# A change to a kernel

A Trainium2 kernel in Tile for eight cores. Each change is traced through the code before it is run; then its result is given, and at the end why.

## The inputs

From the reference program:

~~~python
kernel_name = 'mk_adaln_d1_jaxref_r4_e501ff'
_drawn_inputs = setup_float32
def setup_float32(seed: int=0):
    np.random.seed(seed)
    _w = jnp.asarray
    def _L0_attn_setup():
        import jax, jax.numpy as jnp
        import numpy as np
        N_HEAD = 16
        key = jax.random.key(0)
        k1, k2, k3 = jax.random.split(key, 3)
        B, T, C = (4, 512, 512)
        x = jax.random.normal(k1, (B, T, C), dtype=jnp.float32)
        W_attn = jax.random.normal(k2, (3 * C, C), dtype=jnp.float32) * 0.02
        W_proj = jax.random.normal(k3, (C, C), dtype=jnp.float32) * 0.02
        return {'x': x, 'W_attn': W_attn, 'W_proj': W_proj}
    _L0_attn_in = _L0_attn_setup()
    def _L0_ffn_setup():
        import jax, jax.numpy as jnp
        import numpy as np
        B, P = (32, 64)
        DIMS = [512, 1024, 1024, 512]
        key = jax.random.key(0)
        ks = jax.random.split(key, 7)
        def lin(k, fan_out, fan_in):
            s = 1.0 / np.sqrt(fan_in)
            return jax.random.uniform(k, (fan_out, fan_in), jnp.float32, -s, s)
        return {'classifier_input': jax.random.normal(ks[0], (B, P, DIMS[0]), jnp.float32), 'W1': lin(ks[1], DIMS[1], DIMS[0]), 'b1': jax.random.uniform(ks[2], (DIMS[1],), jnp.float32, -0.02, 0.02), 'W2': lin(ks[3], DIMS[2], DIMS[1]), 'b2': jax.random.uniform(ks[4], (DIMS[2],), jnp.float32, -0.02, 0.02), 'W3': lin(ks[5], DIMS[3], DIMS[2]), 'b3': jax.random.uniform(ks[6], (DIMS[3],), jnp.float32, -0.02, 0.02)}
    _L0_ffn_in = _L0_ffn_setup()
    _L0_c = _w((lambda *s: np.random.randn(*s).astype(np.float32) * 0.05)(8, 512))
    _L0_wmod = _w((lambda *s: np.random.randn(*s).astype(np.float32) * 0.05)(512, 6 * 512) * 512 ** (-0.5))
    _d = {'L0_attn_x': _L0_attn_in['x'], 'L0_attn_W_attn': _L0_attn_in['W_attn'], 'L0_attn_W_proj': _L0_attn_in['W_proj'], 'L0_ffn_W1': _L0_ffn_in['W1'], 'L0_ffn_b1': _L0_ffn_in['b1'], 'L0_ffn_W2': _L0_ffn_in['W2'], 'L0_ffn_b2': _L0_ffn_in['b2'], 'L0_ffn_W3': _L0_ffn_in['W3'], 'L0_ffn_b3': _L0_ffn_in['b3'], 'L0_c': _L0_c, 'L0_wmod': _L0_wmod}
    _x0 = _d['L0_attn_x']
    _d['L0_attn_x'] = jax.random.normal(jax.random.fold_in(jax.random.key(0), 1), (8, 512, 512), dtype=_x0.dtype)
    del _x0
    return _d
def setup_float32(seed=0):
    import zlib
    import numpy as np
    out = dict(_drawn_inputs(seed))
    spreads = {}
    factors = {'L0_attn_W_attn': 8.0,
     'L0_attn_W_proj': 8.0,
     'L0_ffn_W1': 10.56,
     'L0_ffn_b1': 64.0,
     'L0_ffn_b2': 64.0,
     'L0_ffn_b3': 63.723,
     'L0_ffn_W2': 2.973}
    for name, (base, spread) in spreads.items():
        noise = np.random.default_rng([zlib.crc32(name.encode()), seed]).standard_normal(out[name].shape)
        drawn = base * np.exp(spread * noise) if base else spread * noise
        out[name] = jnp.asarray(drawn.astype(out[name].dtype))
    for name, factor in factors.items():
        out[name] = (out[name] * factor).astype(out[name].dtype)
    return out
def setup_inputs():
    return {k: jnp.asarray(v).astype(jnp.bfloat16) for k, v in setup_float32(0).items()}
~~~

## The kernel

This version passes the check below. Lines that stand in the diff are not repeated here, as marked.

~~~python
import concourse.bass as bass
import concourse.tile as tile
from concourse import mybir
from concourse.libnrt import PhysicalAddress, TRN2_NUM_CORES_PER_NODE
from concourse.replica_groups import (
    get_dma_mask_from_physical,
    logical_to_physical_core_id,
)
F32 = mybir.dt.float32
BF16 = mybir.dt.bfloat16
ALU = mybir.AluOpType
ACT = mybir.ActivationFunctionType
AX = mybir.AxisListType
ENG = mybir.EngineType
P = 128
# ... lines 16 to 28 stand in the diff
def input_shard_spec():
    return {
        "L0_attn_x": (BATCH, None, None),
# ... lines 32 to 90 stand in the diff
    phys0 = logical_to_physical_core_id(mine - rank, node)
    me = logical_to_physical_core_id(mine, node)
    target = PhysicalAddress.from_phys(phys0, node_id=node)
    mask = get_dma_mask_from_physical(me, phys0)
    return rank, target.pnc, target.rid, mask
def kernel(tc, ins, outs):
    nc = tc.nc
    x = ins["L0_attn_x"][0]
    c = ins["L0_c"]
    wat, wpr = ins["L0_attn_W_attn"], ins["L0_attn_W_proj"]
    w1, w2, w3 = ins["L0_ffn_W1"], ins["L0_ffn_W2"], ins["L0_ffn_W3"]
    b1, b2, b3 = ins["L0_ffn_b1"], ins["L0_ffn_b2"], ins["L0_ffn_b3"]
    wmod = ins["L0_wmod"]
    out = outs[0]
    V, S, G, T = nc.vector, nc.scalar, nc.gpsimd, nc.tensor
    from contextlib import ExitStack
# ... lines 107 to 114 stand in the diff
        S.dma_start(out=c_sb[:], in_=c[0, :].rearrange("(k p) -> p k", p=P))
        for i in range(4):
            nc.sync.dma_start(out=x_sb[:, i, :], in_=x[i * P:(i + 1) * P, :])
        wm = cp.tile([P, 4, 3072], BF16, name="wm")
        wmr = wmod.rearrange("(k p) j -> p k j", p=P)
        for j in (0, 512):
            nc.sync.dma_start(out=wm[:, :, j:j + 512], in_=wmr[:, :, j:j + 512])
        waT = cp.tile([P, 4, 1536], BF16, name="waT")
        wpT = cp.tile([P, 4, 512], BF16, name="wpT")
        w1T = cp.tile([P, 4, 1024], BF16, name="w1T")
        w2T = cp.tile([P, 8, 1024], BF16, name="w2T")
        w3T = cp.tile([P, 8, 512], BF16, name="w3T")
        for f0, f1 in ((0, 256), (512, 768), (1024, 1536), (256, 512), (768, 1024)):
            nc.sync.dma_start_transpose(out=waT[:, :, f0:f1], in_=wat[f0:f1, :])
        b_sb = cp.tile([20, P], BF16, name="b_sb")
        nc.sync.dma_start(out=b_sb[0:8, :], in_=b1.rearrange("(k p) -> k p", p=P))
        nc.sync.dma_start(out=b_sb[8:16, :], in_=b2.rearrange("(k p) -> k p", p=P))
        nc.sync.dma_start(out=b_sb[16:20, :], in_=b3.rearrange("(k p) -> k p", p=P))
        nc.sync.dma_start(out=wm[:, :, 1024:3072], in_=wmr[:, :, 1024:3072])
        nc.sync.dma_start_transpose(out=wpT[:], in_=wpr[:, :])
        for f in range(2):
            nc.sync.dma_start_transpose(
                out=w1T[:, :, f * 512:(f + 1) * 512], in_=w1[f * 512:(f + 1) * 512, :])
        for f in range(4):
            nc.sync.dma_start_transpose(
                out=w2T[:, :, f * 256:(f + 1) * 256], in_=w2[f * 256:(f + 1) * 256, :])
        for f in range(2):
            nc.sync.dma_start_transpose(
                out=w3T[:, :, f * 256:(f + 1) * 256], in_=w3[f * 256:(f + 1) * 256, :])
        ident = cp.tile([P, P], BF16, name="ident")
        G.memset(ident[:], 0.0)
        G.affine_select(out=ident[:], in_=ident[:], compare_op=ALU.not_equal, fill=1.0,
# ... lines 147 to 153 stand in the diff
        V.memset(eps[:], 1e-5)
        one = cp.tile([P, 1], F32, name="one")
        V.memset(one[:], 1.0)
        mhalf = cp.tile([P, 4], F32, name="mhalf")
# ... lines 158 to 168 stand in the diff
        S.activation(ca[:], ca[:], ACT.Ln, bias=one[:])
        th = wk.tile([P, 4], F32, name="th")
        V.scalar_tensor_tensor(out=th[:], in0=c_sb[:], scalar=0.0, in1=ca[:], op0=ALU.min, op1=ALU.subtract)
        S.activation(th[:], th[:], ACT.Exp)
        V.tensor_tensor(out=th[:], in0=th[:], in1=c_sb[:], op=ALU.mult)
        sc = cp.tile([P, 3, 4], BF16, name="sc")
        for q in range(3):
            V.tensor_copy(out=sc[:, q, :], in_=th[:])
            if q < 2:
# ... lines 178 to 184 stand in the diff
                             rhs=sc[:, :, k], start=(k == 0), stop=(k == 3))
            V.tensor_reduce(out=md[:, j0:j1], in_=mp[:], axis=AX.X, op=ALU.add)
        def layernorm(src, dst, w):
            n = len(src)
            st = wk.tile([P, n, 6], F32, name="st" + w)
            mv = wk.tile([P, n, 2], F32, name="mv" + w)
            for k in range(n):
                V.bn_stats(out=st[:, k, :], in_=src[k])
                V.bn_aggr(out=mv[:, k, :], in_=st[:, k, :])
            rs = wk.tile([P, n], F32, name="rs" + w)
            S.activation(rs[:], mv[:, :, 1], ACT.Ln, bias=eps[:])
            S.activation(rs[:], rs[:], ACT.Exp, scale=-0.5)
            for k in range(n):
                V.tensor_scalar(out=dst[k], in0=src[k], scalar1=mv[:, k, 0:1], scalar2=rs[:, k:k + 1],
                                op0=ALU.subtract, op1=ALU.mult)
        xn = cp.tile([P, 4, 512], BF16, name="xn")
        for i in (0, 2):
            layernorm([x_sb[:, i, :], x_sb[:, i + 1, :]], [xn[:, i, :], xn[:, i + 1, :]], "1")
        mod_cols(0, 8)
# ... lines 204 to 210 stand in the diff
                S.activation(h1T[:, ct, :], tp[:], ACT.Identity, bias=md[:, ct:ct + 1], scale=md[:, 4 + ct:5 + ct])
            else:
                V.tensor_scalar(out=h1T[:, ct, :], in0=tp[:], scalar1=md[:, 4 + ct:5 + ct],
                                scalar2=md[:, ct:ct + 1], op0=ALU.mult, op1=ALU.add)
        cm = cp.tile([P, 2, 544], BF16, name="cm")
        lN, lT = (cm[:, k, 0:512].rearrange("p (b q) -> p b q", b=4) for k in (0, 1))
        rN, rT = cm[:, 0, 512:544], cm[:, 1, 512:544]
        h = slice(0, 32)
        G.memset(cm[h], 0.0)
        G.affine_select(out=lN[h], in_=lN[h], compare_op=ALU.not_equal, fill=1.0,
                        base=-1, pattern=[[32, 4], [-1, P]], channel_multiplier=1)
        G.affine_select(out=lN[0:1], in_=lN[0:1], compare_op=ALU.is_ge, fill=1.0,
                        base=0, pattern=[[-32, 4], [1, P]], channel_multiplier=0)
        G.affine_select(out=rN[h], in_=rN[h], compare_op=ALU.is_gt, fill=-1e30,
                        base=0, pattern=[[-1, 32]], channel_multiplier=1)
        G.affine_select(out=lT[h], in_=lT[h], compare_op=ALU.not_equal, fill=1.0,
                        base=0, pattern=[[32, 4], [-1, P]], channel_multiplier=1)
        G.memset(lT[0:1], 0.0)
        G.affine_select(out=lT[0:1], in_=lT[0:1], compare_op=ALU.is_gt, fill=1.0,
                        base=32, pattern=[[32, 4], [-1, P]], channel_multiplier=0)
        G.affine_select(out=rT[h], in_=rT[h], compare_op=ALU.is_ge, fill=-1e30,
                        base=0, pattern=[[1, 32]], channel_multiplier=-1)
        G.memset(rT[0:1], -1e30)
        for r in range(1, 4):
            G.tensor_copy(out=cm[32 * r:32 * r + 32], in_=cm[h])
        sel4 = cp.tile([P, 4], BF16, name="sel4")
        G.memset(sel4[:], 0.0)
        for r in range(4):
            G.affine_select(out=sel4[:], in_=sel4[:], compare_op=ALU.not_equal, fill=-1.0,
                            base=-32 * r, pattern=[[-1, 4]], channel_multiplier=1)
        sel = cp.tile([P, 4, P], BF16, name="sel")
        G.tensor_copy(out=sel[:], in_=sel4[:, :, None].to_broadcast([P, 4, P]))
# ... lines 243 to 250 stand in the diff
            def run(eng):
                if eng == "ACT":
                    S.activation(dst, src[0], ACT.Copy)
                else:
                    V.tensor_copy(out=dst, in_=src[0])
            return run
        def by_row(eng, dst, src, scale):
            if eng == "ACT":
                S.activation(dst, src, ACT.Copy, scale=scale)
            else:
                V.tensor_scalar(out=dst, in0=src, scalar1=scale, scalar2=None, op0=ALU.mult)
        EVAC = {"ACT": 0.5, "DVE": 0.62}
        def qk(g, prio):
            out = []
# ... lines 265 to 286 stand in the diff
        gate = cp.tile([P, 12], F32, name="gate")
        def folds(prio):
            reduced = []
# ... lines 290 to 310 stand in the diff
                sg = wk.tile([P, 2, 4], F32, name="sg")
                V.tensor_scalar(out=ab[:], in0=md2, scalar1=-1.0, scalar2=0.25, op0=ALU.mult, op1=ALU.max)
                V.tensor_scalar(out=sg[:], in0=md2, scalar1=0.0, scalar2=2.0, op0=ALU.is_ge, op1=ALU.mult)
                V.tensor_tensor(out=ab[:], in0=ab[:], in1=md2, op=ALU.max)
                V.tensor_scalar(out=md[:, 16:20], in0=md[:, 16:20], scalar1=1.0, scalar2=None, op0=ALU.add)
                V.scalar_tensor_tensor(out=gate[:, 0:8].rearrange("p (a b) -> p a b", b=4), in0=sg[:], scalar=-1.0,
                                       in1=ab[:], op0=ALU.add, op1=ALU.mult)
                V.tensor_tensor(out=gate[:, 8:12], in0=gate[:, 4:8], in1=bT[:, 16:20], op=ALU.mult)
            gt = add("gates", prio, {"DVE": 0.85}, gates, reduced + [bt])
            rows = []
            for q in range(3):
                dgs, gp = [], []
                def diag(eng, q=q, dgs=dgs):
                    for ct in range(4):
                        dg = wk.tile([P, P], BF16, name="dg", bufs=12)
# ... lines 326 to 359 stand in the diff
            sq, mp, mT, sk, PT = {}, [], [], [], []
# ... lines 361 to 367 stand in the diff
                            k0 = i * P + 32 * b
                            T.matmul(sq[r][:, :, k0:k0 + 32], lhsT=lN[pr, b, :], rhs=rN[pr, None, :].to_broadcast([32, ng, 32]),
                                     start=(b == 0), stop=False, skip_group_check=True)
                    for gi in range(ng):
                        for r in rs:
                            pr = slice(32 * r, 32 * r + 32)
                            T.matmul(sq[r][:, gi, :], lhsT=QT[pr, g0 + gi, i * P:n * P], rhs=KT[pr, g0 + gi, 0:n * P],
# ... lines 375 to 398 stand in the diff
                        T.matmul(sk[r][:, :, i, 32 * b:32 * b + 32], lhsT=lT[pr, b, :],
                                 rhs=rT[pr, None, :].to_broadcast([32, ng, 32]),
                                 start=(b == 0), stop=False, skip_group_check=True)
                for gi in range(ng):
                    for j in range(n):
                        for r in range(4):
                            pr = slice(32 * r, 32 * r + 32)
                            T.matmul(sk[r][:, gi, j, :], lhsT=KT[pr, g0 + gi, j * P:(j + 1) * P],
                                     rhs=QT[pr, g0 + gi, i * P:n * P], start=False, stop=False, skip_group_check=True)
                for gi in range(ng):
                    for r in range(4):
# ... lines 410 to 426 stand in the diff
                                for r in range(4):
                                    h = (g0 + s0 + gi) * 4 + r
# ... lines 429 to 448 stand in the diff
            mv = wk.tile([P, 2], F32, name="mv2", bufs=4)
            ve = wk.tile([P, 1], F32, name="ve2", bufs=4)
            rs = wk.tile([P, 1], F32, name="rs2", bufs=4)
            xn2 = wk.tile([P, 512], BF16, name="xn2", bufs=4)
            h2 = wk.tile([P, 4, P], BF16, name="h2", bufs=4)
# ... lines 454 to 460 stand in the diff
                V.bn_stats(out=st[:], in_=x1[:])
# ... lines 462 to 473 stand in the diff
            xbj = add(f"xb{i}", prio + 5, {"POOL": 1.15}, lambda eng: G.tensor_tensor(
# ... lines 475 to 482 stand in the diff
                    fp = []
                    ms = []
# ... lines 485 to 526 stand in the diff
                    first = arm.logical % TRN2_NUM_CORES_PER_NODE
# ... lines 528 to 552 stand in the diff
~~~

## The check

Each version is built for the chip and then run in the instruction-level simulator with its race detector on. The run must end, and the outputs must be finite and agree with the reference within bounds. A version can fail by a data race, a semaphore race, a deadlock, NaN or inf, wrong values, a read of memory that it has not written, or a refusal by the build. The simulator fills memory that was never written with NaN and refuses most reads of bytes that still belong to an earlier tile. Tile gives a tile its slot at its first write; tiles of one tag take their slots in the order in which the code first writes them, while other ready work may be reordered; a deadlock over slots is found when the kernel is built. The race detector takes semaphore waits and drains, with what follows from them, as order. Queue order serves between TensorE's matmuls and transposes, except in the row-tile case below; on another engine it does not order a compute instruction's write after an earlier compute instruction's read, whatever the distance. It also counts as data races, when nothing orders them, two engines on one PSUM bank and 32-partition quadrant, reads included; two matmuls from different row tiles of one tiling mode into one bank and quadrant; and two Pool instructions in which different Q7 cores both read or both write the same 16 partitions, the cores being counted from each operand's start partition. A wait on an engine's compute instruction covers its earlier compute instructions. Most reads of SBUF or PSUM bytes last written under another tensor's name are refused, padding included.

## Change 1, to the kernel above

~~~diff
--- before.py
+++ after.py
@@ -16,13 +16,38 @@
 BATCH = ("core_a", "core_b", "hbm")
 NG = {0: 4, 1: 2, 2: 1, 3: 1}
 SCALE = float(32.0 ** -0.5)
-SBANKS = 6
 ORDER = (2, 0, 1, 3)
 SPLIT = ((0, 1, 2, 3),)
 VPRIO = 105
 FOLD = 360
 LEAD = 90
-LOOK = (2,)
+SEQ = """
+qk5 qk1 qk0 qke0:ACT qke5:DVE qke1:DVE S31.0 mx31.2 mx31.3 mx31.1 mx31.0 qk4 qke4:ACT qk3 qke3:ACT S10.0
+mx10.2 mx10.1 open mx10.0 mx10.3 qk7 bt btc qk6 qke7:ACT S23.0 mx23.0 mx23.3 mx23.2 mx23.1 mtp31 mT31:ACT
+mtp10 mT10:ACT qk2 S20.0 mx20.3 mx20.2 mx20.1 mx20.0 v2 qke2:ACT qke6:ACT S00.0 mx00.3 mx00.2 ve2:ACT mx00.0
+mod1 modr1 mtp23 mT23:ACT mod0 ST10 v1 ex10.1 modr0 mx00.1 gates diag0:DVE S33.0 mx33.2 ex10.0 mtp00 ex10.3
+ex10.2 ve1:ACT mx33.3 mx33.1 mx33.0 mT00:ACT v3 ve3:ACT gp0 gpe0:ACT wp1 ST00 ex00.0 wp0 ex00.1 S12.0 mx12.0
+mx12.2 mx12.3 ex00.2 mtp33 mT33:ACT mx12.1 ex00.3 v0 ve0:ACT mtp20 mT20:ACT ST33 ex33.3 wp3 wp2 ex33.2 S21.0
+mx21.2 ex33.0 mx21.0 AV10.0 ln10.0 mx21.3 mx21.1 er10.0 mu10.0 ex33.1 ST20 diag1:DVE ex20.2 S22.0 mx22.3
+mx22.2 ex20.3 ex20.0 mtp12 AV00.0 ex20.1 mx22.0 ln00.0 mT12:ACT AV00.2 ln00.2 er00.0 er00.2 mx22.1 AV20.0
+ln20.0 er20.0 ST12 ex12.2 ex12.3 mtp22 mu00.0 mu00.2 mT22:DVE mu20.0 gp1 ex12.0 gpe1:DVE S30.0 mtp21 mT21:ACT
+mx30.1 mx30.0 ex12.1 ST22 ex22.2 w33 ex22.1 ex22.0 mx30.3 mx30.2 S32.0 mx32.3 ex22.3 mx32.1 AV12.0 ln12.0
+er12.0 ST31 ex31.1 ex31.3 ex31.2 mx32.2 ex31.0 pj0 mx32.0 ST23 ex23.3 ex23.1 mtp32 mT32:ACT ex23.0 mu12.0 pj1
+x10 w37 ST21 bs0 pw0 ex23.2 ex21.2 ex21.1 AV22.0 ex21.3 sbr AV23.0 ln23.0 diag2:DVE ln22.0 x11 bs1 er23.0
+mu23.0 ST32 AV31.0 ex21.0 AV21.0 ex32.1 xn0 mtp30 ex32.2 b1mm tp0 er22.0 pw1 xn1 mu22.0 ln21.0 er21.0 mu21.0
+mT30:ACT ex32.0 tp1 w10:DVE w34 b1 ex32.3 pj2 w13:DVE w11:DVE ST30 h20:ACT ex30.1 w12:DVE h21:DVE ex30.2 f10.0
+f10.1 f10.2 f10.4 f11.0 x12 bs2 pw2 r10.0:ACT xn2 f10.3 r10.2:DVE f10.5 AV33.0 AV32.0 ex30.3 ex30.0 AV30.0 tp2
+ln32.0 er32.0 w35 ln31.0 er31.0 gp2 h22:ACT f10.6 w31 r10.4:DVE mu32.0 f11.1 ln30.0 f10.7 r10.6:ACT er30.0
+f12.4 w36 f12.5 f12.6 f12.7 mu30.0 r12.6:DVE ln33.0 er33.0 gpe2:DVE xb0 f12.0 f12.1 f12.2 f20.0 f12.3
+r12.2:ACT f20.1 r20.0:DVE f11.4 f11.5 r11.0:ACT f20.4 r12.0:ACT f11.6 f11.7 mu31.0 w30 w32 mu33.0 pj3 f11.2
+f11.3 r11.4:DVE r12.4:ACT f22.4 f22.0 f22.1 r22.0:ACT f22.2 f22.3 x13 bs3 pw3 xb3 xn3 f22.5 r11.2:ACT
+r22.4:DVE f22.6 tp3 f22.7 f20.2 f20.3 f20.5 f20.6 r22.2:ACT r11.6:DVE f21.4 r22.6:DVE f32.0.0 f32.2.0 f32.4.0
+f32.6.0 xb2 res2.0 send2.0 h23:ACT f13.0 f13.1 f13.2 f13.3 r13.2:ACT r20.4:DVE f20.7 xb1 r20.6:ACT f21.5 f21.0
+f21.1 r20.2:DVE f30.0.0 f30.2.0 f30.4.0 f30.6.0 res0.0 f21.6 f21.7 r21.6:ACT f21.2 r21.0:ACT f21.3 r21.2:ACT
+f13.4 f13.5 f13.6 f13.7 r21.4:DVE f31.0.0 f31.2.0 r13.4:ACT f31.4.0 r13.6:DVE f31.6.0 res1.0 r13.0:ACT send0.0
+send1.0 f23.0 f23.1 f23.2 f23.3 r23.0:ACT f23.4 f23.5 f23.6 r23.4:ACT f23.7 r23.6:DVE r23.2:ACT f33.0.0
+f33.2.0 f33.4.0 f33.6.0 res3.0 f33.0.256 send3.0 f33.2.256 f33.4.256 f33.6.256 res3.256 send3.256
+""".split()
 RELU = -300
 LN = -200
 TAIL = (500, 500, 500, 500)
@@ -32,59 +57,50 @@
         "L0_c": (BATCH, None),
     }
 class Plan:
-    CROSS, SAME = 0.2, 0.1
-    def __init__(self, slots):
-        self.free = {k: [0.0] * n for k, n in slots.items()}
-        self.left, self.jobs, self.log = [], [], []
-    def add(self, name, prio, cost, run, deps=(), mode=None, take=(), give=(), after=0.0):
+    CROSS, SAME, SWITCH = 0.2, 0.1, 0.11
+    def __init__(self, pools):
+        self.pools = pools
+        self.free = {b: 0.0 for b in range(len(pools))}
+        self.jobs = {}
+        self.banks = []
+    def add(self, name, prio, cost, run, deps=(), mode=None, take=0, give=(), after=0.0):
+        assert name not in self.jobs, name
         job = dict(name=name, prio=prio, cost=cost, run=run, deps=[d for d in deps if d], mode=mode,
-                   take=list(take), give=list(give), after=after, end=None, eng=None)
-        self.left.append(job)
+                   take=take, give=list(give), after=after, end=None, eng=None, banks=[])
+        self.jobs[name] = job
         return job
-    def start(self, job, eng, busy, mode):
-        t = max(busy[eng], job["after"])
-        for d in job["deps"]:
-            if d["end"] is None:
-                return None
-            lag = 0.0 if eng == d["eng"] == "PE" else self.SAME if eng == d["eng"] else self.CROSS
-            t = max(t, d["end"] + lag)
-        for pool in set(job["take"]):
-            n = job["take"].count(pool)
-            have = sorted(self.free[pool])
-            if len(have) < n:
-                return None
-            t = max(t, have[n - 1] + self.CROSS)
-        if eng == "PE" and job["mode"] != mode:
-            t = max(t, busy[eng] + 0.11)
-        return t
-    def trace(self):
+    def bank(self, shape, dtype, name):
+        return self.pools[self.banks.pop(0)].tile(shape, dtype, name=name, tag="b")
+    def trace(self, seq):
         busy, mode = {"PE": 0.0, "ACT": 0.0, "DVE": 0.0, "POOL": 0.0}, None
-        while self.left:
-            ready = []
-            for job in self.left:
-                best = None
-                for eng, cost in job["cost"].items():
-                    t = self.start(job, eng, busy, mode)
-                    if t is not None and (best is None or t + cost < best[0] + job["cost"][best[1]]):
-                        best = (t, eng)
-                if best:
-                    ready.append((best[0], best[1], job))
-            t0, eng, _ = min(ready, key=lambda r: (r[0], r[2]["prio"]))
-            t, eng, job = min((r for r in ready if r[1] == eng and r[0] <= t0 + 0.15),
-                              key=lambda r: (r[2]["prio"], r[0]))
-            self.left.remove(job)
-            for pool in job["take"]:
-                self.free[pool].sort()
-                self.free[pool].pop(0)
+        assert len(seq) == len(self.jobs)
+        owed, freed = {}, {}
+        for job in self.jobs.values():
+            for d, k in job["give"]:
+                owed[d["name"], k] = owed.get((d["name"], k), 0) + 1
+        for item in seq:
+            name, _, eng = item.partition(":")
+            job = self.jobs[name]
+            eng = eng or next(iter(job["cost"]))
+            t = max(busy[eng] + (self.SWITCH if eng == "PE" and job["mode"] != mode else 0.0), job["after"])
+            for d in job["deps"]:
+                t = max(t, d["end"] + (0.0 if eng == d["eng"] == "PE" else self.SAME if eng == d["eng"] else self.CROSS))
+            for _ in range(job["take"]):
+                b = min(self.free, key=lambda b: (self.free[b], b))
+                t = max(t, self.free.pop(b) + self.CROSS)
+                job["banks"].append(b)
             if eng == "PE":
                 mode = job["mode"]
             job["eng"], job["end"] = eng, t + job["cost"][eng]
             busy[eng] = job["end"]
-            for pool in job["give"]:
-                self.free[pool].append(job["end"])
-            self.log.append((t, job["end"], eng, job["name"]))
+            for d, k in job["give"]:
+                key = d["name"], k
+                owed[key] -= 1
+                freed[key] = max(freed.get(key, 0.0), job["end"])
+                if not owed[key]:
+                    self.free[d["banks"][k]] = freed[key]
+            self.banks = list(job["banks"])
             job["run"](eng)
-        return max(busy.values())
 def rank0_route(arm):
     node, rank = arm.pa.node_id, arm.logical % 8
     mine = arm.logical % TRN2_NUM_CORES_PER_NODE
@@ -107,8 +123,7 @@
     with ExitStack() as ctx:
         cp = ctx.enter_context(tc.sbuf_pool(name="const", bufs=1))
         wk = ctx.enter_context(tc.sbuf_pool(name="work", bufs=2))
-        ps = ctx.enter_context(tc.psum_pool(name="ps", bufs=SBANKS))
-        pg = ctx.enter_context(tc.psum_pool(name="pg", bufs=8 - SBANKS))
+        banks = [ctx.enter_context(tc.psum_pool(name=f"bank{b}", bufs=1)) for b in range(8)]
         S.preload_act_table_set("natural_log_exp_and_others")
         x_sb = cp.tile([P, 4, 512], BF16, name="x_sb")
         c_sb = cp.tile([P, 4], BF16, name="c_sb")
@@ -147,7 +162,7 @@
                         base=0, pattern=[[-1, P]], channel_multiplier=1)
         zero = cp.tile([P, 512], BF16, name="zero")
         V.memset(zero[:], 0.0)
-        warm = ps.tile([P, 512], F32, name="warm", tag="s")
+        warm = banks[7].tile([P, 512], F32, name="warm", tag="b")
         for k in range(20):
             T.matmul(warm[:], lhsT=zero[:, 0:P], rhs=zero[:], start=True, stop=True)
         eps = cp.tile([P, 1], F32, name="eps")
@@ -158,11 +173,11 @@
         G.memset(mhalf[:], -0.5)
         ones = cp.tile([P, P], BF16, name="ones")
         V.memset(ones[:], 1.0)
-        M = []
+        M = {}
         for i in range(4):
-            m = cp.tile([P, P], BF16, name=f"M{i}")
-            V.memset(m[:], 0.0)
-            M.append(m)
+            for g0 in range(0, 4, NG[i]):
+                M[i, g0] = cp.tile([P, P], BF16, name=f"M{i}{g0}")
+                G.memset(M[i, g0][:], 0.0)
         ca = wk.tile([P, 4], F32, name="ca")
         S.activation(ca[:], c_sb[:], ACT.Abs)
         S.activation(ca[:], ca[:], ACT.Exp, scale=-1.0)
@@ -178,7 +193,7 @@
                 V.tensor_tensor(out=th[:], in0=th[:], in1=sc[:, q, :], op=ALU.subtract)
         md = cp.tile([P, 24], F32, name="md")
         def mod_cols(j0, j1):
-            mp = pg.tile([P, j1 - j0, 3], F32, name="mp", tag="g")
+            mp = banks[4].tile([P, j1 - j0, 3], F32, name="mp", tag="b")
             for j in range(j0, j1):
                 for k in range(4):
                     T.matmul(mp[:, j - j0, :], lhsT=wm[:, k, j * P:(j + 1) * P],
@@ -204,7 +219,7 @@
         V.tensor_scalar(out=md[:, 4:8], in0=md[:, 4:8], scalar1=1.0, scalar2=None, op0=ALU.add)
         h1T = cp.tile([P, 4, 512], BF16, name="h1T")
         for ct in range(4):
-            tp = ps.tile([P, 512], BF16, name="tp", tag="s")
+            tp = banks[ct].tile([P, 512], BF16, name="tp", tag="b")
             for i in range(4):
                 T.transpose(tp[:, i * P:(i + 1) * P], xn[:, i, ct * P:(ct + 1) * P], ident[:])
             if ct % 2:
@@ -243,8 +258,8 @@
         QT = cp.tile([P, 4, 512], BF16, name="QT")
         KT = cp.tile([P, 4, 512], BF16, name="KT")
         vsb = cp.tile([P, 4, 512], BF16, name="vsb")
-        plan = Plan({"s": SBANKS, "g": 8 - SBANKS})
-        add = plan.add
+        plan = Plan(banks)
+        add, bank = plan.add, plan.bank
         def cols(n):
             return n / 1950.0
         def copy(dst, src):
@@ -265,22 +280,22 @@
             for ft, dst, after in ((g, QT, 2.7 * (g > 1)), (4 + g, KT, 3.9 * (g > 1))):
                 qp = []
                 def mm(eng, ft=ft, qp=qp):
-                    qp.append(pg.tile([P, 512], F32, name="qp", tag="g")[:])
+                    qp.append(bank([P, 512], F32, name="qp")[:])
                     for ct in range(4):
                         T.matmul(qp[0], lhsT=waT[:, ct, ft * P:(ft + 1) * P], rhs=h1T[:, ct, :],
                                  start=(ct == 0), stop=(ct == 3))
-                m = add(f"qk{ft}", prio, {"PE": cols(2048)}, mm, take="g", after=after)
-                out.append(add(f"qke{ft}", prio, EVAC, copy(dst[:, g, :], qp), [m], give="g"))
+                m = add(f"qk{ft}", prio, {"PE": cols(2048)}, mm, take=1, after=after)
+                out.append(add(f"qke{ft}", prio, EVAC, copy(dst[:, g, :], qp), [m], give=[(m, 0)]))
             return out
         def vproj(i, prio):
             vp = []
             def mm(eng):
-                vp.append(pg.tile([P, 512], F32, name="vp", tag="g")[:])
+                vp.append(bank([P, 512], F32, name="vp")[:])
                 for ct in range(4):
                     T.matmul(vp[0], lhsT=h1T[:, ct, i * P:(i + 1) * P], rhs=waT[:, ct, 1024:1536],
                              start=(ct == 0), stop=(ct == 3))
-            m = add(f"v{i}", prio, {"PE": cols(2048)}, mm, take="g", after=1.5)
-            return add(f"ve{i}", prio, EVAC, copy(vsb[:, i, :], vp), [m], give="g")
+            m = add(f"v{i}", prio, {"PE": cols(2048)}, mm, take=1, after=1.5)
+            return add(f"ve{i}", prio, EVAC, copy(vsb[:, i, :], vp), [m], give=[(m, 0)])
         gb_sb = cp.tile([P, 3, 512], BF16, name="gb_sb")
         bT = cp.tile([P, 20], F32, name="bT")
         b1T = cp.tile([P, 8], F32, name="b1T")
@@ -290,21 +305,21 @@
             for half in (0, 1):
                 j0, mp = 8 + 8 * half, []
                 def mm(eng, j0=j0, mp=mp):
-                    mp.append(pg.tile([P, 8, 3], F32, name="mp", tag="g"))
+                    mp.append(bank([P, 8, 3], F32, name="mp"))
                     for j in range(8):
                         for k in range(4):
                             T.matmul(mp[0][:, j, :], lhsT=wm[:, k, (j0 + j) * P:(j0 + j + 1) * P],
                                      rhs=sc[:, :, k], start=(k == 0), stop=(k == 3))
                 def red(eng, j0=j0, mp=mp):
                     V.tensor_reduce(out=md[:, j0:j0 + 8], in_=mp[0][:], axis=AX.X, op=ALU.add)
-                m = add(f"mod{half}", prio, {"PE": 0.9}, mm, take="g", after=11.4)
-                reduced.append(add(f"modr{half}", prio, {"DVE": 0.1}, red, [m], give="g"))
+                m = add(f"mod{half}", prio, {"PE": 0.9}, mm, take=1, after=11.4)
+                reduced.append(add(f"modr{half}", prio, {"DVE": 0.1}, red, [m], give=[(m, 0)]))
             bp = []
             def biasT(eng):
-                bp.append(pg.tile([P, 20], BF16, name="bp", tag="g"))
+                bp.append(bank([P, 20], BF16, name="bp"))
                 T.transpose(bp[0][:], b_sb[:], ident[0:20, 0:20])
-            bt = add("bt", prio, {"PE": 0.05}, biasT, take="g", after=5.5)
-            bt = add("btc", prio, {"DVE": 0.1}, lambda eng: V.tensor_copy(out=bT[:], in_=bp[0][:]), [bt], give="g")
+            bt = add("bt", prio, {"PE": 0.05}, biasT, take=1, after=5.5)
+            bt = add("btc", prio, {"DVE": 0.1}, lambda eng: V.tensor_copy(out=bT[:], in_=bp[0][:]), [bt], give=[(bt, 0)])
             def gates(eng):
                 md2 = md[:, 8:24].rearrange("p (a b) -> p a b", b=4)[:, 0:4:3, :]
                 ab = wk.tile([P, 2, 4], F32, name="ab")
@@ -326,34 +341,33 @@
                         by_row(eng, dg[:], ident[:], gate[:, q * 4 + ct:q * 4 + ct + 1])
                         dgs.append(dg)
                 def spread(eng, dgs=dgs, gp=gp):
-                    gp.append(pg.tile([P, 512], F32, name="gp", tag="g")[:])
+                    gp.append(bank([P, 512], F32, name="gp")[:])
                     for ct in range(4):
                         T.matmul(gp[0][:, ct * P:(ct + 1) * P], lhsT=ones[:], rhs=dgs[ct][:], start=True, stop=True)
                 d = add(f"diag{q}", prio + q, {"DVE": 0.65, "ACT": 1.2}, diag, [gt])
-                m = add(f"gp{q}", prio + q, {"PE": cols(512)}, spread, [d], take="g")
-                rows.append(add(f"gpe{q}", prio + q, EVAC, copy(gb_sb[:, q, :], gp), [m], give="g"))
+                m = add(f"gp{q}", prio + q, {"PE": cols(512)}, spread, [d], take=1)
+                rows.append(add(f"gpe{q}", prio + q, EVAC, copy(gb_sb[:, q, :], gp), [m], give=[(m, 0)]))
             wps = [add(f"wp{c}", prio + 1, {"DVE": 0.35}, lambda eng, c=c: V.tensor_tensor(
                 out=wpT[:, c, :], in0=wpT[:, c, :], in1=gb_sb[:, 0, :], op=ALU.mult), [rows[0]], after=13.5)
                 for c in range(4)]
             b1p, sbr = [], wk.tile([P, 4], BF16, name="sbr")
             def b1mm(eng):
-                b1p.append(pg.tile([P, 8], F32, name="b1p", tag="g"))
+                b1p.append(bank([P, 8], F32, name="b1p"))
                 for ft in range(8):
                     for ct in range(4):
                         T.matmul(b1p[0][:, ft:ft + 1], lhsT=w1T[:, ct, ft * P:(ft + 1) * P], rhs=sbr[:, ct:ct + 1],
                                  start=(ct == 0), stop=(ct == 3))
             sb = add("sbr", prio + 1, {"DVE": 0.08}, lambda eng: V.tensor_copy(out=sbr[:], in_=md[:, 12:16]), reduced)
-            m = add("b1mm", prio + 2, {"PE": 0.9}, b1mm, [sb], take="g", after=17.5)
+            m = add("b1mm", prio + 2, {"PE": 0.9}, b1mm, [sb], take=1, after=17.5)
             b1 = add("b1", prio + 2, {"DVE": 0.1}, lambda eng: V.tensor_tensor(
-                out=b1T[:], in0=b1p[0][:], in1=bT[:, 0:8], op=ALU.add), [m, bt], give="g")
+                out=b1T[:], in0=b1p[0][:], in1=bT[:, 0:8], op=ALU.add), [m, bt], give=[(m, 0)])
             w1s = [add(f"w1{c}", prio + 3, {"DVE": 0.41, "ACT": 1.1}, lambda eng, c=c: by_row(
                 eng, w1T[:, c, :], w1T[:, c, :], md[:, 16 + c:17 + c]), [gt, m]) for c in range(4)]
             w3s = [add(f"w3{c}", prio + 3, {"POOL": 1.1}, lambda eng, c=c: G.tensor_tensor(
                 out=w3T[:, c, :], in0=w3T[:, c, :], in1=gb_sb[:, 1, :], op=ALU.mult), [rows[1]], after=31.0) for c in range(8)]
             return wps, rows, w1s + [b1], w3s
         aT = [cp.tile([P, 4, P], BF16, name=f"aT{i}") for i in range(4)]
-        st_jobs = []
-        def attention(i, g0, prio, qkdeps, vdeps):
+        def attention(i, g0, prio, qkdeps, vdeps, pt, ptdeps):
             ng, n = NG[i], i + 1
             w = ng * n * P
             name = f"{i}{g0}"
@@ -361,7 +375,7 @@
             def scores(rs):
                 def run(eng):
                     for r in rs:
-                        sq[r] = ps.tile([P, ng, n * P], F32, name="sq", tag="s")
+                        sq[r] = bank([P, ng, n * P], F32, name="sq")
                     for b in range(4):
                         for r in rs:
                             pr = slice(32 * r, 32 * r + 32)
@@ -375,24 +389,23 @@
                                      start=False, stop=(gi == ng - 1), skip_group_check=True)
                 return run
             mx = []
-            for rs, look in zip(SPLIT, LOOK):
-                before = st_jobs[-look] if len(st_jobs) >= look else None
-                m = add(f"S{name}.{rs[0]}", prio - LEAD, {"PE": cols(ng * P) + cols(w) + 0.05}, scores(rs), qkdeps + [before],
-                        mode=32, take="s" * len(rs))
+            for rs in SPLIT:
+                m = add(f"S{name}.{rs[0]}", prio - LEAD, {"PE": cols(ng * P) + cols(w) + 0.03}, scores(rs), qkdeps,
+                        mode=32, take=len(rs))
                 for r in rs:
                     mx.append(add(f"mx{name}.{r}", prio - LEAD, {"DVE": w / 960.0 + 0.065}, lambda eng, r=r: V.tensor_reduce(
-                        out=M[i][:, 32 * r + g0:32 * r + g0 + ng], in_=sq[r][:], axis=AX.X, op=ALU.max), [m], give="s"))
+                        out=M[i, g0][:, 32 * r + g0:32 * r + g0 + ng], in_=sq[r][:], axis=AX.X, op=ALU.max), [m], give=[(m, rs.index(r))]))
             def maxT(eng):
-                mp.append(ps.tile([P, P], BF16, name="mtp", tag="s"))
-                T.transpose(mp[0][:], M[i][:], ident[:])
+                mp.append(bank([P, P], BF16, name="mtp"))
+                T.transpose(mp[0][:], M[i, g0][:], ident[:])
             def maxcopy(eng):
-                mT.append(wk.tile([P, P], BF16, name="mT", bufs=3))
+                mT.append(wk.tile([P, P], BF16, name="mT", bufs=11))
                 copy(mT[0][:], [mp[0][:]])(eng)
-            m = add(f"mtp{name}", prio, {"PE": 0.07}, maxT, mx, take="s")
-            mt = add(f"mT{name}", prio - 1, {"DVE": 0.14, "ACT": 0.21}, maxcopy, [m], give="s")
+            m = add(f"mtp{name}", prio, {"PE": 0.07}, maxT, mx, take=1)
+            mt = add(f"mT{name}", prio - 1, {"DVE": 0.14, "ACT": 0.21}, maxcopy, [m], give=[(m, 0)])
             def probs(eng):
                 for r in range(4):
-                    sk.append(ps.tile([P, ng, n, P], F32, name="sk", tag="s"))
+                    sk.append(bank([P, ng, n, P], F32, name="sk"))
                 for b in range(4):
                     for r in range(4):
                         pr = slice(32 * r, 32 * r + 32)
@@ -410,17 +423,16 @@
                         pr = slice(32 * r, 32 * r + 32)
                         T.matmul(sk[r][:, gi, :, :], lhsT=sel[pr, g0 + gi, :], rhs=mT[0][pr, None, :].to_broadcast([32, n, P]),
                                  start=False, stop=(gi == ng - 1), skip_group_check=True)
-                PT.append(wk.tile([P, 4, ng, n, P], BF16, name="PT", bufs=3))
-            m = add(f"ST{name}", prio, {"PE": cols(ng * P) + 2 * cols(w) + 0.05}, probs, [mt], mode=32, take="ssss")
-            st_jobs.append(m)
+                PT.append(pt[:, 0:4 * w].rearrange("p (r g j q) -> p r g j q", r=4, g=ng, j=n))
+            m = add(f"ST{name}", prio, {"PE": cols(ng * P) + 2 * cols(w) + 0.03}, probs, [mt] + ptdeps, mode=32, take=4)
             ex = [add(f"ex{name}.{r}", prio, {"ACT": w / 1200.0 + 0.06}, lambda eng, r=r: S.activation(
-                PT[0][:, r], sk[r][:], ACT.Exp, scale=SCALE), [m], give="s") for r in range(4)]
+                PT[0][:, r], sk[r][:], ACT.Exp, scale=SCALE), [m], give=[(m, r)]) for r in range(4)]
             nsub = min(ng, 2)
             done = []
             for s0 in range(0, ng, nsub):
                 av, rec = [], []
                 def outs(eng, s0=s0, av=av):
-                    av.append(pg.tile([P, 2, nsub, P], F32, name="av", tag="g"))
+                    av.append(bank([P, 2, nsub, P], F32, name="av"))
                     for kind in (1, 0):
                         for gi in range(nsub):
                             for j in range(n):
@@ -429,20 +441,20 @@
                                     lhsT = ones[:, 0:32] if kind else vsb[:, j, h * 32:(h + 1) * 32]
                                     T.matmul(av[0][32 * r:32 * r + 32, kind, gi, :], lhsT=lhsT,
                                              rhs=PT[0][:, r, s0 + gi, j, :], start=(j == 0), stop=(j == n - 1))
-                def logden(eng, av=av, rec=rec):
-                    rec.append(wk.tile([P, nsub, P], F32, name="rec", bufs=3))
+                def logden(eng, s0=s0, av=av, rec=rec):
+                    rec.append(cp.tile([P, nsub, P], F32, name=f"rec{name}{s0}"))
                     S.activation(rec[0][:], av[0][:, 1], ACT.Ln)
-                m = add(f"AV{name}.{s0}", prio, {"PE": 2 * nsub * n * (cols(P) + 0.004) + 0.05}, outs, ex + vdeps, mode="col", take="g")
-                ln = add(f"ln{name}", prio - 1, {"ACT": 0.06 + nsub * 0.107}, logden, [m])
-                er = add(f"er{name}", prio - 1, {"ACT": 0.1 + nsub * 0.107}, lambda eng, rec=rec: S.activation(
+                m = add(f"AV{name}.{s0}", prio, {"PE": 2 * nsub * n * (cols(P) + 0.004) + 0.05}, outs, ex + vdeps, mode="col", take=1)
+                ln = add(f"ln{name}.{s0}", prio - 1, {"ACT": 0.06 + nsub * 0.107}, logden, [m])
+                er = add(f"er{name}.{s0}", prio - 1, {"ACT": 0.1 + nsub * 0.107}, lambda eng, rec=rec: S.activation(
                     rec[0][:], rec[0][:], ACT.Exp, scale=-1.0), [ln])
-                done.append(add(f"mu{name}", prio, {"DVE": 0.07 + nsub * 0.134}, lambda eng, s0=s0, av=av, rec=rec: V.tensor_tensor(
-                    out=aT[i][:, g0 + s0:g0 + s0 + nsub, :], in0=av[0][:, 0], in1=rec[0][:], op=ALU.mult), [er], give="g"))
+                done.append(add(f"mu{name}.{s0}", prio, {"DVE": 0.07 + nsub * 0.134}, lambda eng, s0=s0, av=av, rec=rec: V.tensor_tensor(
+                    out=aT[i][:, g0 + s0:g0 + s0 + nsub, :], in0=av[0][:, 0], in1=rec[0][:], op=ALU.mult), [er], give=[(m, 0)]))
             return done
         res = cp.tile([P, 4, 512], BF16, name="res")
         land = cp.tile([P, 7, 4, 512], BF16, name="land")
         def ffn(i, lnp, prio, heads, wps, rows, w1s, w3s):
-            yp, tp2, op = [], [], []
+            yp, tp2 = [], []
             x1 = cp.tile([P, 512], BF16, name=f"x1{i}")
             xb = cp.tile([P, 512], F32, name=f"x1b{i}")
             st = wk.tile([P, 6], F32, name="st2", bufs=4)
@@ -454,7 +466,7 @@
             g1 = wk.tile([P, 8, P], BF16, name="g1", bufs=4)
             g2 = wk.tile([P, 8, P], BF16, name="g2", bufs=4)
             def proj(eng):
-                yp.append(pg.tile([P, 512], F32, name="yp", tag="g")[:])
+                yp.append(bank([P, 512], F32, name="yp")[:])
                 for ct in range(4):
                     T.matmul(yp[0], lhsT=aT[i][:, ct, :], rhs=wpT[:, ct, :], start=(ct == 0), stop=(ct == 3))
             def stats(eng):
@@ -462,12 +474,12 @@
                 V.bn_aggr(out=mv[:], in_=st[:])
                 V.tensor_scalar(out=ve[:], in0=mv[:, 1:2], scalar1=1e-5, scalar2=None, op0=ALU.add)
             def flip(eng):
-                tp2.append(pg.tile([P, 4, P], BF16, name="tp2", tag="g")[:])
+                tp2.append(bank([P, 4, P], BF16, name="tp2")[:])
                 for ct in range(4):
                     T.transpose(tp2[0][:, ct, :], xn2[:, ct * P:(ct + 1) * P], ident[:])
-            m = add(f"pj{i}", lnp, {"PE": cols(2048)}, proj, heads + wps, take="g")
+            m = add(f"pj{i}", lnp, {"PE": cols(2048)}, proj, heads + wps, take=1)
             m = add(f"x1{i}", lnp, {"DVE": 0.62}, lambda eng: V.tensor_tensor(
-                out=x1[:], in0=yp[0], in1=x_sb[:, i, :], op=ALU.add), [m], give="g")
+                out=x1[:], in0=yp[0], in1=x_sb[:, i, :], op=ALU.add), [m], give=[(m, 0)])
             bs = add(f"bs{i}", lnp, {"DVE": 1.0}, stats, [m])
             pw = add(f"pw{i}", lnp, {"POOL": 0.6}, lambda eng: G.tensor_tensor(
                 out=rs[:], in0=ve[:], in1=mhalf[:, 0:1], op=ALU.pow), [bs])
@@ -475,8 +487,8 @@
                 out=xb[:], in0=x1[:], in1=gb_sb[:, 2, :], op=ALU.add), [m, rows[2], pw])
             m = add(f"xn{i}", lnp, {"DVE": 0.34}, lambda eng: V.tensor_scalar(
                 out=xn2[:], in0=x1[:], scalar1=mv[:, 0:1], scalar2=rs[:], op0=ALU.subtract, op1=ALU.mult), [pw])
-            m = add(f"tp{i}", lnp, {"PE": cols(512)}, flip, [m], take="g")
-            ins_ = [add(f"h2{i}", lnp, EVAC, copy(h2[:], tp2), [m], give="g")] + w1s
+            m = add(f"tp{i}", lnp, {"PE": cols(512)}, flip, [m], take=1)
+            ins_ = [add(f"h2{i}", lnp, EVAC, copy(h2[:], tp2), [m], give=[(m, 0)])] + w1s
             for l, (w, nk, src, dst, bt, b0, after) in enumerate(((w1T, 4, h2, g1, b1T, 0, 0.0), (w2T, 8, g1, g2, bT, 8, 25.6))):
                 outs_ = []
                 for f0 in (0, 4):
@@ -485,42 +497,48 @@
                     for f in range(4):
                         def mm(eng, f=f, f0=f0, fp=fp, w=w, nk=nk, src=src):
                             if not fp:
-                                fp.append(pg.tile([P, 4, P], F32, name="fp", tag="g"))
+                                fp.append(bank([P, 4, P], F32, name="fp"))
                             for ct in range(nk):
                                 T.matmul(fp[0][:, f, :], lhsT=w[:, ct, (f0 + f) * P:(f0 + f + 1) * P], rhs=src[:, ct, :],
                                          start=(ct == 0), stop=(ct == nk - 1))
                         ms.append(add(f"f{l + 1}{i}.{f0 + f}", prio + 1 + l + f0 / 10 - f / 100, {"PE": nk * cols(P)}, mm, ins_ + ms[-1:],
-                                      take="" if ms else "g", after=after))
-                    def relus(eng, f0=f0, fp=fp, dst=dst, bt=bt, b0=b0):
-                        for f in range(4):
-                            d, sr = dst[:, f0 + f, :], fp[0][:, f, :]
-                            bias = bt[:, b0 + f0 + f:b0 + f0 + f + 1]
-                            if eng == "DVE":
-                                V.tensor_scalar(out=d, in0=sr, scalar1=bias, scalar2=0.0, op0=ALU.add, op1=ALU.max)
-                            else:
-                                S.activation(d, sr, ACT.Relu, bias=bias)
-                    outs_.append(add(f"r{l + 1}{i}.{f0}", prio + RELU + 1 + l + f0 / 10, {"DVE": 0.82, "ACT": 1.02}, relus, ms, give="g"))
+                                      take=not ms, after=after))
+                    for f in (0, 2):
+                        def relus(eng, f=f, f0=f0, fp=fp, dst=dst, bt=bt, b0=b0):
+                            for q in (f, f + 1):
+                                d, sr = dst[:, f0 + q, :], fp[0][:, q, :]
+                                bias = bt[:, b0 + f0 + q:b0 + f0 + q + 1]
+                                if eng == "DVE":
+                                    V.tensor_scalar(out=d, in0=sr, scalar1=bias, scalar2=0.0, op0=ALU.add, op1=ALU.max)
+                                else:
+                                    S.activation(d, sr, ACT.Relu, bias=bias)
+                        outs_.append(add(f"r{l + 1}{i}.{f0 + f}", prio + RELU + 1 + l + f0 / 10, {"DVE": 0.41, "ACT": 0.51}, relus,
+                                         [ms[f + 1]], give=[(ms[0], 0)]))
                 ins_ = outs_
-            ms = []
-            for c in range(0, 8, 2):
-                def mm(eng, c=c):
-                    if not c:
-                        op.append(pg.tile([P, 512], F32, name="op", tag="g")[:])
-                    for ct in (c, c + 1):
-                        T.matmul(op[0], lhsT=g2[:, ct, :], rhs=w3T[:, ct, :], start=(ct == 0), stop=(ct == 7))
-                ms.append(add(f"f3{i}.{c}", prio + 3, {"PE": cols(1024)}, mm, ins_ + w3s + ms[-1:], take="" if ms else "g"))
-            return add(f"res{i}", prio + 3, {"DVE": 0.62}, lambda eng: V.tensor_tensor(
-                out=res[:, i, :], in0=op[0], in1=xb[:], op=ALU.add), [ms[-1], xbj], give="g")
+            done = []
+            parts = ((0, 256), (256, 512)) if i == ORDER[-1] else ((0, 512),)
+            for o0, o1 in parts:
+                op, ms = [], []
+                for c in range(0, 8, 2):
+                    def mm(eng, c=c, op=op, o0=o0, o1=o1):
+                        if not c:
+                            op.append(bank([P, o1 - o0], F32, name="op")[:])
+                        for ct in (c, c + 1):
+                            T.matmul(op[0], lhsT=g2[:, ct, :], rhs=w3T[:, ct, o0:o1], start=(ct == 0), stop=(ct == 7))
+                    ms.append(add(f"f3{i}.{c}.{o0}", prio + 3, {"PE": cols(2 * (o1 - o0))}, mm, ins_ + w3s + ms[-1:], take=not ms))
+                done.append((o0, o1, add(f"res{i}.{o0}", prio + 3, {"DVE": 0.07 + (o1 - o0) / 930.0}, lambda eng, op=op, o0=o0, o1=o1: V.tensor_tensor(
+                    out=res[:, i, o0:o1], in0=op[0], in1=xb[:, o0:o1], op=ALU.add), [ms[-1], xbj], give=[(ms[0], 0)])))
+            return done
         group = {}
         def open_gather(eng):
             group["cc"] = ctx.enter_context(tc.collective(
-                replica_groups=[list(range(8))], shared_outs=[land[:]], sems=4))
-        def send(i):
+                replica_groups=[list(range(8))], shared_outs=[land[:]], sems=5))
+        def send(i, o0, o1, sem):
             cc = group["cc"]
             for arm in tc.SwitchCoreId([ENG.Pool, ENG.SP]):
                 rank, pnc, rid, mask = rank0_route(arm)
                 if rank:
-                    cc.remote_dma(land[:, rank - 1, i, :], res[:, i, :], remote_sem=cc.sems[i],
+                    cc.remote_dma(land[:, rank - 1, i, o0:o1], res[:, i, o0:o1], remote_sem=cc.sems[sem],
                                   pid=pnc, routing_id=rid, dma_engine_mask=mask)
                 else:
                     cc.wait_entry_barrier(synchronizes=[land[:]])
@@ -528,25 +546,35 @@
                     me = logical_to_physical_core_id(first, arm.pa.node_id)
                     total = sum(get_dma_mask_from_physical(
                         logical_to_physical_core_id(first + r, arm.pa.node_id), me).bit_count() for r in range(1, 8))
-                    nc.sync.dma_start(out=out[0, i * P:(i + 1) * P, :], in_=res[:, i, :])
-                    cc.wait_inc(cc.sems[i], total, acquire=[land[:, :, i, :]])
-                    nc.sync.dma_start(
-                        out=out[1:8, i * P:(i + 1) * P, :].rearrange("b p o -> p b o"), in_=land[:, :, i, :])
-        last = [add("open", 0, {"POOL": 1.0}, open_gather, after=31.0)]
+                    nc.sync.dma_start(out=out[0, i * P:(i + 1) * P, o0:o1], in_=res[:, i, o0:o1])
+                    cc.wait_inc(cc.sems[sem], total, acquire=[land[:, :, i, o0:o1]])
+                    nc.sync.dma_start(out=out[1:8, i * P:(i + 1) * P, o0:o1].rearrange("b p o -> p b o"),
+                                      in_=land[:, :, i, o0:o1])
+        last = add("open", 0, {"POOL": 1.0}, open_gather, after=31.0)
+        sent = 0
         qks, vs = {}, []
         for g in range(4):
             qks[g] = qk(g, 100 * g - 30)
             if g == 0:
                 vs = [vproj(i, VPRIO) for i in range(4)]
         wps, rows, w1s, w3s = folds(FOLD)
+        job = plan.jobs
+        wmf = wm[:].rearrange("p k j -> p (k j)")
+        pts = [(cp.tile([P, 2048], BF16, name=f"PT{k}")[:], []) for k in range(3)]
+        pts.append((xn[:].rearrange("p k j -> p (k j)"), []))
+        pts += [(wmf[:, k * 2048:(k + 1) * 2048], [job["mod0"], job["mod1"]]) for k in range(6)]
+        pts.append((h1T[:].rearrange("p k j -> p (k j)"), [job[f"qk{f}"] for f in range(8)] + [job[f"v{k}"] for k in range(4)]))
         prio = 100
         for k, i in enumerate(ORDER):
             heads = []
             for g0 in range(0, 4, NG[i]):
                 deps = [d for g in range(g0, g0 + NG[i]) for d in qks[g]]
-                heads += attention(i, g0, prio, deps, vs)
+                heads += attention(i, g0, prio, deps, vs, *pts.pop(0))
                 prio += 100
             done = ffn(i, prio + LN, prio + TAIL[k], heads, wps, rows, w1s, w3s)
-            last.append(add(f"send{i}", prio, {"POOL": 1.0}, lambda eng, i=i: send(i), [done, last[-1]]))
+            for o0, o1, job in done:
+                last = add(f"send{i}.{o0}", prio, {"POOL": 1.0},
+                           lambda eng, a=(i, o0, o1, sent): send(*a), [job, last])
+                sent += 1
         with tc.manual_schedule(engines={ENG.PE, ENG.Activation, ENG.DVE, ENG.Pool}):
-            plan.trace()
+            plan.trace(SEQ)
~~~

### Trace

1. The diff, in order.
 - Constants: `SBANKS` and `LOOK` go; `SEQ` fixes the job order and engines.
 - `Plan`: the chooser becomes a replay of `SEQ` with named banks 0..7.
 - Pools `ps`/`pg` become eight one-slot PSUM pools, tag "b"; `warm` uses bank 7, `mp` bank 4, `tp` banks 0-3.
 - `M` becomes 11 tiles, memset on Pool. `give` now names a job and a bank index.
 - `PT` is carved from three const tiles, `xn`, six pieces of `wm`, and `h1T`. `mT` gets 11 slots; `rec` gets one const tile per use.
 - FFN relus run in pairs of columns. The last row block's third matmul and send are split at column 256; `sems=5`. `open` moves early in the replay.

2. Does `SEQ` match the jobs? `assert len(seq) == len(self.jobs)` and `self.jobs[name]` would stop the build. Attention names appear 11 times each: S 31,10,23,20,00,33,12,21,22,30,32; ST 10,00,33,20,12,22,31,23,21,32,30. AV, ln, er and mu appear 12 times each, with 00 in `.0` and `.2`. Each FFN has 16 f1/f2 items and 8 relus; f33 and res3 occur for 0 and 256. Four wp, four w1, eight w3, five sends and one `open` are present. Nothing is missing or doubled.

3. Is any dependency listed later than its user? `d["end"] + ...` with None would raise. S31.0 needs qke1 and qke5, both listed before it. S00.0 needs all eight qke; qke2 and qke6 stand just ahead. ST33 needs all qk and v; v0 precedes it. AV10.0 needs ve0, which precedes. pj3 follows mu30, mu32, mu31, mu33. f20.0 follows r10.0, .2, .4, .6. f32.0.0 follows w32, the last of the eight w3. f23.0 follows r13.0. res1.0 follows xb1. All deps have an end by then.

4. Do the banks run out at `min(self.free, ...)`? Start with 8. qk5, qk1, qk0 leave 5; three qke restore 8; S31.0 leaves 4, its mx restore 8. Middle: ST10 brings 6 to 2, v1 1, ex10.1 2, modr0 3, mx00.1 4, S33.0 takes 4 and leaves 0; mx33.2 returns one before mtp00 takes it. Later: ST32 leaves 2, AV31 1, ex21.0 2, AV21.0 1, ex32.1 2, mtp30 1, ex32.2 2, b1mm 1, tp0 0; then mu22, mu21, mT30, ex32.0 give 4, tp1 3, b1 and ex32.3 5, pj2 4, ST30 0. gp2 also reaches 0, then h22 frees one; f20.4 reaches 0 and r12.0 frees one. It never goes below zero.

5. Can a slot wait cycle? A bank re-enters `free` only when `if not owed[key]`, so each taker is traced after every reader of the old tile. For `fp`, both relus carry `give=[(ms[0], 0)]`, so owed is 2. For `av`, ln and er precede mu, the giver. In `give=[(m, 0)]` within `m = add(...)`, the argument is evaluated before rebinding, so it names the producer. Each engine's waits therefore point backward in trace order, and no cycle forms.

6. `warm` has no reader. Who takes bank 7 next? qk5, qk1, qk0 take 0, 1, 2; S31.0 takes 3-6, all with time 0.0; qk4 takes 7. Both are full 128-row matmuls, for which TensorE order serves. Elsewhere a reader stands between successive tiles of a bank, so a 32-row matmul in a reused bank follows the old matmul through that reader's wait.

7. Paired relus: r10.0 on ACT is traced after f10.2 and before f10.3, on one bank. Is that a PSUM conflict? The Trainium skill's PSUM page makes any two engines on one bank and quadrant collide, reads included. Here the four columns are one tile `fp`, and same-bank accesses by two engines within a tensor are serialized, so r10.0 waits for f10.2 and f10.3 waits for r10.0; r10.2 on DVE likewise follows r10.0. That f10.3 has `start=True` and clears the bank's bits costs nothing: earlier columns have finished their accumulation, and their data stays.

8. Other accumulations: f12.3 and f20.0 interleave, but in different banks, and the same page limits a clear to the 2 KiB bank of the output. `op` of 256 columns is a new bank for o0=256, with start at ct 0 and stop at 7.

9. PT pieces. Widths 4*w: i=0 2048, i=1 2048, i=2 1536, i=3 2048; each piece holds 2048. `wm` is 4*3072=12288 = 6*2048. Pieces are 3+1+6+1=11 for 11 calls. ORDER gives 20,21,22 the new tiles, 23 `xn`, 00 wm piece 0, 10 and 12 pieces 1-2, 30,31,32 pieces 3-5, 33 `h1T`.

10. Are old contents still wanted? `wm` is read by the first `mod_cols` and by mod0, mod1; ST10, the first user, is listed right after mod0, and ex10 writes wm afterwards. `xn` is read only by the transposes into `tp`, before the plan. `h1T` is read by qk and v, all traced before ST33. Each writer is traced after the readers of the same tile, so the write waits. Names are unchanged between write and read: `PT` reads go through the same `wm`, `xn`, `h1T`, and every column read by AV is written by ex.

11. `M[i, g0]`: mx writes columns 32*r+g0 on; the rest stay 0.0 from `G.memset`. mtp reads all 128 columns, all written. `sel[pr, g0 + gi, :]` picks the row written. Pool memset to SBUF is legal, and whole-partition tiles give core k its own 16 partitions.

12. Space: PT is 12 KiB before and after; mT grows 2 KiB, rec about 5 KiB, M 1.75 KiB. The large tiles (wm 24, land 28, weights 48, res, aT, QT, KT, vsb) come to 120 KiB, and all the printed tiles together to about 206 KiB, just below about 208 KiB.

13. Sends: `sent` runs 0..4 for blocks 2, 0, 1, 3, 3, under `sems=5`, so each semaphore has one wait and one set of senders. send3.0 reads res columns 0:256 while res3.256 writes 256:512; the bytes are disjoint. `land` slices match in send, acquire and output.

14. `open` early: do ready signals meet the weight transposes? The Trainium skill's hang page warns about transposes beside remote writes. Transposes are traced earlier, and Tile serializes transposes against collectives and remote sends; Pool may stall, but no transpose waits on Pool. How the collective signals at opening is not printed.

15. Weighing: no fault was found. The riskiest access is ex10 writing into `wm`; the `[job["mod0"], job["mod1"]]` dependency and the SEQ position after mod0 close it. Behind it stand the early collective and the paired relus. The forecast is a pass.

Verdict before the run: it passes the check (chance of passing: 82 in 100).

### Result

The version passed the check.

## Why change 1 passed

A near version deadlocked:

~~~text
concourse.bass_interp.DeadlockException: Deadlock detected!
Tile fp_2109 (needed by I-2110, InstMatmult from kernel.py::494) is waiting for a slot of tag 'b' of pool 'bank4' (bufs=1); all of that tag's slots are held by fp_2033.
If the tiles on a line above must be live at the same time, raise bufs= for their tag or give some of them another tag.
Core 0, ins I-2111, InstMatmult from kernel.py::494 deadlocked waiting for instruction I-2110, InstMatmult from kernel.py::494 to start in instruction I-2111
Core 0, ins I-2112, InstMatmult from kernel.py::494 deadlocked waiting for instruction I-2111, InstMatmult from kernel.py::494 to start in instruction I-2112
[cut]
~~~

From that version to this one:

~~~diff
--- before.py
+++ after.py
@@ -75,4 +75,8 @@
         busy, mode = {"PE": 0.0, "ACT": 0.0, "DVE": 0.0, "POOL": 0.0}, None
         assert len(seq) == len(self.jobs)
+        owed, freed = {}, {}
+        for job in self.jobs.values():
+            for d, k in job["give"]:
+                owed[d["name"], k] = owed.get((d["name"], k), 0) + 1
         for item in seq:
             name, _, eng = item.partition(":")
@@ -91,5 +95,9 @@
             busy[eng] = job["end"]
             for d, k in job["give"]:
-                self.free[d["banks"][k]] = job["end"]
+                key = d["name"], k
+                owed[key] -= 1
+                freed[key] = max(freed.get(key, 0.0), job["end"])
+                if not owed[key]:
+                    self.free[d["banks"][k]] = freed[key]
             self.banks = list(job["banks"])
             job["run"](eng)
~~~

The replay hands out banks by hand, and each bank is a pool with `bufs=1`, so a bank may return to `self.free` only after every reader of its tile has been traced. The place most likely to break is `fp`: the change splits its relus into two jobs, both with `give=[(ms[0], 0)]`. `owed` counts two for that key, and `if not owed[key]` holds the bank back until the second relu.

The near version ran `self.free[d["banks"][k]] = job["end"]` at the first relu. The bank was then free in the plan while the other pair of columns was still unread. A later `f…` job took it, its matmul entered the TensorE queue, and the second relu of the old tile came later in the trace. The message shows this: `fp_2109` waits for tag 'b' of `bank4`, held by `fp_2033`, and the following matmuls wait behind I-2110. The printed part of the message stops there, but `SEQ`, which the two versions share, shows how such a cycle closes: `r20.0:DVE` gives its bank back before `f20.2`, `f20.3` and `r20.2` are traced, so a taker listed in between, such as `f22.4`, would wait for a tile whose own remaining matmuls stand behind it on TensorE. The rule, one slot per bank and release after the last accessor, comes from the code and the message.

The trace in hindsight. The forecast was right, and step 5 decided it: `if not owed[key]` with "owed is 2" is the line whose absence deadlocked the near version. Step 4's sampled bank counts recount correctly under last-reader release, including the zeros at S33.0, tp0, ST30, gp2 and f20.4. Step 12's growth figures hold: 8 more `mT` slots of 256 bytes are 2 KiB, and 7 more `M` tiles 1.75 KiB. Step 6's bank order, qk4 on bank 7, also recounts. Step 14 rested on unprinted collective code; the pass settles that doubt for the simulator only, and transposes beside remote signals on a chip are not run. Step 7's same-bank ordering is settled likewise for the simulator.

To carry over. When a kernel assigns one-slot PSUM pools by its own bookkeeping and a tile's reader is split into several jobs, check that the bank is marked free only after the last reader in trace order, since an earlier release can deadlock the build over the slot.
